# A change to a kernel

A Trainium2 kernel in raw Bass. Each change is traced through the code before it is run; then its result is given, and at the end why.

## The inputs

From the reference program:

~~~python
kernel_name = 'mk_vit_tower_cls_d1_tok_img1024_r4_9eadd8'
~~~

The reference program's inputs, by name, type and shape:

~~~text
x: float32 [8, 256, 256, 1]
cls_tok: float32 [1, 1, 256]
L0_tok_Wa: float32 [1024, 1]
L0_tok_ba: float32 [1]
L0_tok_Wd1: float32 [3072, 3]
L0_tok_bd1: float32 [3]
L0_tok_Wd2: float32 [12288, 3]
L0_tok_bd2: float32 [3]
L0_tok_Wd3: float32 [49152, 3]
L0_tok_bd3: float32 [3]
L0_attn_W_qkv: float32 [4, 256, 3072]
L0_attn_W_r: float32 [4, 256, 1024]
L0_attn_W_o: float32 [4, 1024, 256]
L0_attn_u: float32 [16, 64]
L0_attn_v: float32 [16, 64]
L0_attn_ln1_g: float32 [4, 256]
L0_attn_ln1_b: float32 [4, 256]
L0_attn_W_ff1: float32 [4, 256, 1024]
L0_attn_b_ff1: float32 [4, 1024]
L0_attn_W_ff2: float32 [4, 1024, 256]
L0_attn_b_ff2: float32 [4, 256]
L0_attn_ln2_g: float32 [4, 256]
L0_attn_ln2_b: float32 [4, 256]
L0_ffn_macro_w: float32 [256, 4]
L0_ffn_micro_w: float32 [4, 256, 2]
L0_ffn_gate_w: float32 [8, 256, 512]
L0_ffn_up_w: float32 [8, 256, 512]
L0_ffn_down_w: float32 [8, 512, 256]
~~~

## The kernel

This version passes the check below. Parts that the changes do not touch are left out, as marked.

~~~python
from contextlib import ExitStack
import numpy as np
import concourse.bass as bass
# ... lines 4 to 9 stand in the diff
P = 128
B = 8
IMG = 256
D = IMG
KC = D // P
S = IMG + 1
CLS = IMG
L, H, DH, DF = 4, 16, 64, 1024
HD = H * DH
NP = HD // P
QT = 2
FC = DF // P
EPS = 1e-5
WS = 16.0
NT = B * QT + 1
# ... lines 25 to 30 stand in the diff
SPLIT = 256
G1, B1, G2, B2, BF2, BF1 = 0, 2, 4, 6, 8, 10
PAR_COLS = 18
BF1W = PAR_COLS
PAR_ALL = BF1W + FC
def const_arrays():
    pos = np.arange(S - 1, -1, -1, dtype=np.float32)
    freq = (np.float32(1.0) / np.power(np.float32(10000.0), np.arange(0, D, 2, dtype=np.float32) / np.float32(D))).astype(np.float32)
    ang = pos[:, None] * freq[None, :]
    r = np.concatenate([np.sin(ang), np.cos(ang)], axis=-1).astype(np.float32)
    r = np.concatenate([r[1:], r[:1]], axis=0)
    rT = np.ascontiguousarray(r.T.reshape(KC, P, S).transpose(1, 0, 2))
    p = np.arange(P)
    head = 2 * np.arange(NP)[None, :] + (p[:, None] >= DH)
    hmask = (head[:, :, None] == np.arange(H)[None, None, :]).astype(np.float32)
    sel = np.zeros((P, NP, P), np.float32)
# ... lines 47 to 57 stand in the diff
        bias = sb("gate_bias", [P, 10])
        scale = sb("gate_scale", [P, 10])
        half = sb("half", [P, 2, B, 8, 32])
        det = [sb("det1", [P, B, 3, 128]), sb("det2", [P, B, 3, 32]), sb("det3", [P, B, 3, 8])]
        app = [sb("app1", [P, B, 4, 32]), sb("app2", [P, B, 2, 16]), sb("app3", [P, B, 1, 8])]
        junk = sb("junk", [P, 384])
        part = sb("part", [P, B, 10])
        z = sb("z", [P, B, 10])
        top = sb("top", [P, B, 3])
# ... lines 67 to 70 left out
        xt = sb("xt", [P, NT, D])
        stats = sb("stats", [P, NT, 6])
        mv = sb("mv", [P, NT, 2])
        rstd = sb("rstd", [P, 3, NT])
# ... lines 75 to 77 left out
        cls_row = sb("cls_row", [B, D])
        bank = [ctx.enter_context(nc.psum_tensor(f"ta{i}", [P, 512], F32)) for i in range(8)]
        ident = keep["ident"]
        img_in, wd_in, small_in = sem("img_in"), sem("wd_in"), sem("small_in")
        dve = sem("dve_step")
        const_ok, part_ok, tot_ok, logit_ok, exp_ok, rec_ok = map(sem, (
            "const_ok", "part_ok", "tot_ok", "logit_ok", "exp_ok", "rec_ok"))
        h0_out, h0_in, var_ok, ln_ok, y0_ok, xn_ok = map(sem, (
            "h0_out", "h0_in", "var_ok", "ln_ok", "y0_ok", "xn_ok"))
        tr_ok, hi_ok, lo_ok, hd_out = map(sem, ("tr_ok", "hi_ok", "lo_ok", "hd_out"))
        w_in = [sem("w_in0"), sem("w_in1")]
# ... lines 89 to 94 stand in the diff
            sp.dma_start(img[:, :, :, :], io["x"]).then_inc(img_in, 16)
            for i, n in enumerate(("wd3", "wd2", "wd1")):
                sp.dma_start(wd[i][:, :, :], io[n]).then_inc(wd_in, 16)
            sp.dma_start(wa[:, :], io["wa"]).then_inc(wd_in, 16)
            sp.dma_start(bias[:, :], io["gate_bias"].partition_broadcast(P)).then_inc(wd_in, 16)
            sp.dma_start(ident[:, :], io["c_ident"]).then_inc(small_in, 16)
            sp.dma_start(cls_row[:, :], io["cls_tok"].partition_broadcast(B)).then_inc(small_in, 16)
            for i in range(NW):
                if i >= 2:
                    sp.wait_ge(w_lo, i - 1)
                sp.dma_start(wst[:, i % 2, :].rearrange("p (j c) -> p j c", c=SPLIT),
                             io["w"][0, i * CJ:(i + 1) * CJ].rearrange("j p c -> p j c")).then_inc(w_in[i % 2], 16)
            sp.wait_ge(small_in, 32)
            sp.dma_start(io["h0"][B * IMG:TOKENS, :], cls_row[:, :]).then_inc(h0_out, 16)
# ... lines 109 to 115 left out
            sp.dma_start(xt[:, 0:NT - 1, :], io["h0"][0:B * IMG, :].rearrange("(t p) d -> p t d", p=P)).then_inc(h0_in, 16)
            sp.dma_start(xt[0:B, NT - 1, :], io["h0"][B * IMG:TOKENS, :]).then_inc(h0_in, 16)
            sp.wait_ge(lo_ok, B + 1)
            sp.dma_start(io["hd"].rearrange("b p n -> p b n"), hs[:, :, :, :, :].rearrange("p b t k s -> p b (t k s)")).then_inc(hd_out, 16)
            sp.wait_ge(hd_out, 16)
        @block.gpsimd
        def _(pool):
            pool.memset(ones[:, :], 1.0).then_inc(const_ok, 1)
            for a, b_, v in ((0, 1, -0.125), (1, 4, 0.125), (4, 7, 0.25), (7, 10, 0.5)):
                pool.memset(scale[:, a:b_], v).then_inc(const_ok, 1)
            pool.memset(mv[:, :, :], 1.0).then_inc(const_ok, 1)
        @block.scalar
        def _(act):
            nc.scalar.preload_act_table_set("natural_log_exp_and_others")
            for i in range(NW):
                act.wait_ge(w_in[i % 2], 16 * (i // 2 + 1))
                if i * 2048 >= C_O:
                    act.wait_ge(w_centred, i - C_O // 2048 + 1)
                act.activation(keep["w"][:, 0, i * 2048:(i + 1) * 2048], wst[:, i % 2, :], ACT.Copy, scale=WS).then_inc(w_hi, 1)
            act.wait_ge(logit_ok, 1)
            act.activation(e[:, :, :], z[:, :, :], ACT.Exp).then_inc(exp_ok, 1)
            act.wait_ge(var_ok, 1)
            act.activation(rstd[:, 0, :], rstd[:, 2, :], ACT.Ln).then_inc(ln_ok, 1)
            act.wait_ge(ln_ok, 1)
            act.activation(rstd[:, 1, :], rstd[:, 0, :], ACT.Exp, scale=-0.5).then_inc(y0_ok, 1)
            for b in range(B + 1):
                act.wait_ge(tr_ok, b + 1)
                if b < B:
                    dst, src = hs[:, b, 0, :, 0:IMG], bank[b][:, :].rearrange("p (k s) -> p k s", k=KC)
                else:
                    dst, src = hs[:, :, 0, :, CLS].rearrange("p b k -> p k b"), bank[0][:, 0:KC * B].rearrange("p (k b) -> p k b", k=KC)
                act.activation(dst, src, ACT.Copy).then_inc(hi_ok, 1)
        @block.vector
        def _(v):
            n = [0]
            def step(ins, wait=True):
                ins.then_inc(dve, 1)
                n[0] += 1
                if wait:
                    v.wait_ge(dve, n[0])
            def centre_weights(i):
# ... lines 157 to 160 left out
                v.tensor_tensor(t, t, wmean[:, :].unsqueeze(2).broadcast_to([P, CJ, SPLIT]), ALU.add).then_inc(w_centred, 1)
            def split_weights(i):
# ... lines 163 to 166 left out
                v.scalar_tensor_tensor(keep["w"][:, 1, c], wst[:, i % 2, :], WS, keep["w"][:, 0, c],
                                       ALU.mult, ALU.subtract).then_inc(w_lo, 1)
# ... lines 169 to 191 left out
            v.sem_inc(part_ok, 1)
# ... lines 193 to 200 left out
            v.tensor_tensor(z3, z3, top[:, :, :].unsqueeze(3).broadcast_to([P, B, 3, 3]), ALU.subtract).then_inc(logit_ok, 1)
# ... lines 202 to 248 left out
        def _(pe):
            pe.wait_ge(const_ok, 6)
            pe.wait_ge(part_ok, 1)
            pe.matmul(bank[0][:, 0:B * 10], ones[:, :], part[:, :, :].rearrange("p b m -> p (b m)"), start=True, stop=True).then_inc(tot_ok, 1)
            pe.wait_ge(small_in, 32)
            pe.wait_ge(xn_ok, 1)
            for b in range(B):
                for k in range(KC):
                    for j in range(QT):
                        t = pe.transpose(bank[b][:, (k * QT + j) * P:(k * QT + j + 1) * P], xt[:, QT * b + j, k * P:(k + 1) * P], ident[:, :])
                t.then_inc(tr_ok, 1)
            pe.wait_ge(lo_ok, 1)
            for k in range(KC):
                t = pe.transpose(bank[0][:, k * B:(k + 1) * B], xt[0:B, NT - 1, k * P:(k + 1) * P], ident[0:B, 0:B])
            t.then_inc(tr_ok, 1)
def layer_norm_rows(v, step, x, out, stats, mv, rstd, var_ok, y0_ok):
    rows = lambda t: P if t < NT - 1 else B
    for t in range(NT):
        step(v.bn_stats(stats[0:rows(t), t, :], x[0:rows(t), t, :]), t == NT - 1)
    for t in range(NT):
        step(v.bn_aggr(mv[0:rows(t), t, :], stats[0:rows(t), t, :]), t == NT - 1)
    var, y, y2 = rstd[:, 2, :], rstd[:, 1, :], rstd[:, 0, :]
    step(v.tensor_scalar(var, mv[:, :, 1], EPS, None, ALU.add))
    v.sem_inc(var_ok, 1)
    v.wait_ge(y0_ok, 1)
    step(v.tensor_tensor(y2, y, y, ALU.mult))
    step(v.tensor_tensor(y2, y2, var, ALU.mult))
    step(v.tensor_scalar(y2, y2, -0.5, 1.5, ALU.mult, ALU.add))
    step(v.tensor_tensor(y, y, y2, ALU.mult))
    for t in range(NT):
        step(v.tensor_scalar(out[0:rows(t), t, :], x[0:rows(t), t, :], mv[0:rows(t), t, 0:1], rstd[0:rows(t), 1, t:t + 1],
                             ALU.subtract, ALU.mult), t == NT - 1)
class At:
    def __init__(self, eng, g):
        self.eng, self.g, self.kept = eng, g, {}
    def __call__(self, per, off):
        if isinstance(self.g, int):
            return per * self.g + off
        if per not in self.kept:
            self.kept[per] = self.eng.snap(self.g * per)
        return self.kept[per] + off if off else self.kept[per]
    def put(self, reg, per, off):
        value = self(per, off)
        if isinstance(value, int):
            return value
        self.eng.reg_mov(reg, value)
        return reg
    def prepare(self, *pers):
        for per in pers:
            self(per, 0)
# ... lines 299 to 305 left out
        self.first, self.last, self.last_layer = first, last, last_layer
# ... lines 307 to 328 left out
E_CHUNKS = E_COLS // SPLIT
# ... lines 330 to 343 left out
def attention_stage(nc, io, keep):
    with ExitStack() as ctx:
        sb = lambda n, s, d=F32: ctx.enter_context(nc.sbuf_tensor(n, s, d))
        sem = lambda n: ctx.enter_context(nc.semaphore(n))
        W, ident, hcls = keep["w"], keep["ident"], keep["hcls"]
# ... lines 349 to 352 left out
        hmask = sb("hmask", [P, NP, H])
# ... lines 354 to 372 left out
        nb = sb("nb", [P, QT * H])
# ... lines 374 to 380 left out
        hid = pt[:, 0:4, :, :, :].rearrange("p h t k s -> p (h t k s)").rearrange("p (t f s) -> p t f s", t=2, f=FC)
        pkr = sb("pkr", [P, 2, 2, S], F16)
        sel = sb("sel", [P, NP, P], F16)
# ... lines 384 to 397 left out
        bank = [ctx.enter_context(nc.psum_tensor(f"bk{i}", [P, 512], F32)) for i in range(8)]
# ... lines 399 to 404 left out
        cs_done, s_done, t_done, clst_done, key_done = map(sem, ("cs_done", "s_done", "t_done", "clst_done", "key_done"))
# ... lines 406 to 425 left out
        block = ctx.enter_context(nc.Block())
        TERMS = ((0, 0), (0, 1), (1, 0))
# ... lines 428 to 434 left out
        flat = lambda t: t[:, :, :, :].rearrange("p t k s -> p (t k s)")
        @block.sync
        def _(sp):
# ... lines 438 to 447 left out
            count = sp.alloc_register("sp_count")
            def hold(signal, n):
                if not isinstance(n, int):
                    sp.reg_mov(count, n)
                    n = count
                sp.wait_ge(const_ok, CONST)
                sp.wait_ge(signal, n)
# ... lines 455 to 459 left out
            def stack(at):
                hold(proj_lo, at(16, 16))
                hold(s_done, at(32, 0))
                for a in range(2):
                    rows = slice(64 * a, 64 * a + 64)
# ... lines 465 to 480 left out
            def body(at, l, b, kind):
                at.prepare(2, 4, 8, 16)
                n0 = chunks_before(at, l, kind)
                at1 = At(sp, at.g + 1)
# ... lines 485 to 537 left out
        def _(pool):
            count, count2 = pool.alloc_register("pool_count"), pool.alloc_register("pool_count2")
# ... lines 540 to 609 left out
            def body(at, l, b, kind):
                at1 = At(pool, at.g + 1)
# ... lines 612 to 630 left out
        def _(pe):
            mm = pe.matmul
            count = pe.alloc_register("pe_count")
# ... lines 634 to 645 left out
            def project_v(at, u):
                tt, half = divmod(u, 2)
                c0 = C_QKV + 2 * HD + half * 512
# ... lines 649 to 652 left out
            def class_v():
                for half in range(2):
                    c0 = C_QKV + 2 * HD + half * 512
# ... lines 656 to 687 left out
            first = At(pe, 0)
# ... lines 689 to 698 left out
            def body(at, l, b, kind):
                at1 = At(pe, at.g + 1)
# ... lines 701 to 828 left out
        def _(act):
# ... lines 830 to 865 left out
            first = At(act, 0)
# ... lines 867 to 881 left out
            def body(at, l, b, kind):
                at1, atl, atl1 = At(act, at.g + 1), At(act, l), At(act, l + 1)
                act.wait_ge(sc_ok, at(1, 1))
                act.activation(ec[:, :], ec[:, :], ACT.Exp, bias=nbc[:, 0:1], scale=-1.0, accum_out=sumc[:, 0:1]).then_inc(ec_ok, 1)
                for h in range(H):
                    for qt in range(QT):
                        act.wait_ge(s_ok, at(32, 2 * h + qt + 1))
                        act.activation(E[:, h % 2, qt, :], E[:, h % 2, qt, :], ACT.Exp, bias=nb[:, 2 * h + qt:2 * h + qt + 1],
                                       scale=-1.0, accum_out=sums[:, qt, h:h + 1]).then_inc(e_ok, 1)
# ... lines 891 to 953 left out
        def _(v):
            n = [0]
            count = v.alloc_register("dve_count")
# ... lines 957 to 992 left out
            def class_q(at):
                v.wait_ge(proj_lo, at(16, 16))
                for a in range(2):
                    rows = slice(DH * a, DH * a + DH)
# ... lines 997 to 1007 left out
            first = At(v, 0)
# ... lines 1009 to 1030 left out
            def body(at, l, b, kind):
                at1, atl, atl1 = At(v, at.g + 1), At(v, l), At(v, l + 1)
# ... lines 1033 to 1038 left out
                for h in range(H):
# ... lines 1040 to 1042 left out
                    for qt in range(QT):
# ... lines 1044 to 1046 left out
                        v.tensor_tensor_reduce(E[:, h % 2, qt, :], bank[qt][:, 0:S], cb[:, h, :], -SCORE, 3e38,
                                               ALU.add, ALU.min, nb[:, 2 * h + qt:2 * h + qt + 1]).then_inc(s_ok, 1)
# ... lines 1049 to 1056 left out
                    if h == 3:
                        v.wait_ge(pc_hi, at(1, 1))
                        v.tensor_tensor(pt[:, :, 1, :, CLS], bank[6][:, 0:QT * H].rearrange("p (k h) -> p h k", k=QT),
                                        pt[:, :, 0, :, CLS], ALU.subtract).then_inc(pc_lo, 1)
# ... lines 1061 to 1067 left out
                v.reciprocal(rs[:, :, :], sums[:, :, :]).then_inc(rs_ok, 1)
                v.wait_ge(ec_ok, at(1, 1))
                v.tensor_copy(ecr[:, 0, :], ec[:, CLS:S]).then_inc(rs_ok, 1)
                v.reciprocal(ecr[:, 1, :], sumc[:, :]).then_inc(rs_ok, 1)
                p_part(at, H - 1)
                v.wait_ge(key_hi, at(2, 2))
                v.tensor_tensor(pkr[0:H, 1, :, 0:IMG], bank[6][0:H, :].rearrange("p (t s) -> p t s", t=2),
                                pkr[0:H, 0, :, 0:IMG], ALU.subtract).then_inc(key_lo, 1)
                v.tensor_tensor(pkr[0:H, 1, :, CLS:S], ecr[:, :, :], pkr[0:H, 0, :, CLS:S], ALU.subtract).then_inc(key_lo, 1)
# ... lines 1077 to 1095 left out
                for m in range(KC):
# ... lines 1097 to 1099 left out
                    v.tensor_scalar(x[:, m, :], bank[4 + m][:, 0:S], 1.0 / WS, None, ALU.mult).then_inc(x1_ok, 1)
# ... lines 1101 to 1106 left out
                v.scalar_tensor_tensor(y[:, :], t1[:, :], 1.5, y[:, :], ALU.add, ALU.mult).then_inc(newton1, 1)
# ... lines 1108 to 1115 left out
                for k in range(KC):
                    v.wait_ge(z1_hi, at(2, k + 1))
                    v.scalar_tensor_tensor(hmid[:, 1, k, :], x[:, k, :], par[:, B1 + k:B1 + k + 1], hmid[:, 0, k, :],
                                           ALU.add, ALU.subtract).then_inc(z1_lo, 1)
# ... lines 1120 to 1127 left out
                def hidden_lo(j):
                    v.wait_ge(ff1_hi, at(8, j + 1))
                    if j % 2:
                        v.wait_ge(relu_ok, at(4, j // 2 + 1))
                        v.tensor_tensor(hid[:, 1, j, :], rel[:, 1, :], hid[:, 0, j, :], ALU.subtract).then_inc(ff1_lo, 1)
                    else:
                        v.wait_ge(rel_ok, at(4, j // 2 + 1))
                        v.scalar_tensor_tensor(hid[:, 1, j, :], rel[:, 0, :], 1.0 / WS, hid[:, 0, j, :],
                                               ALU.mult, ALU.subtract).then_inc(ff1_lo, 1)
                for j in range(0, FC, 2):
                    v.wait_ge(ff1_hi, at(8, j + 1))
                    v.wait_ge(ff1_lo, at(8, max(j - 1, 0)))
                    v.tensor_scalar(rel[:, 0, :], bank[FB[j % 3]][:, 0:S], par[:, BF1W + j:BF1W + j + 1], 0.0, ALU.add, ALU.max).then_inc(rel_ok, 1)
# ... lines 1141 to 1145 left out
                for m in range(KC):
                    if m == KC - 1:
                        sum_squares(sq2_ok, at(2, 2), sum2_ok)
                    v.wait_ge(sq2_ok, at(2, m + 1))
                    v.tensor_scalar(x[:, m, :], bank[4 + m][:, 0:S], 1.0 / WS, par[:, BF2 + m:BF2 + m + 1], ALU.mult, ALU.add).then_inc(x2_ok, 1)
            iterations(v, body)
            variance_y(y2_ok, L * B, 7, vy_ok)
def expert_stage(nc, io, keep):
    with ExitStack() as ctx:
        sb = lambda n, s, d=F32: ctx.enter_context(nc.sbuf_tensor(n, s, d))
# ... lines 1156 to 1164 stand in the diff
        rstd = sb("rstd2", [P, 3, NT])
        rw = sb("rw", [P, KC, E_G + E_N])
        rw2 = sb("rw2", [P, 2, KC, E_G + E_N], F16)
        s_ = sb("route_s", [P, NT, E_G + E_N])
# ... lines 1169 to 1227 stand in the diff
            act.wait_ge(var_ok, 1)
            act.activation(rstd[:, 0, :], rstd[:, 2, :], ACT.Ln).then_inc(ln_ok, 1)
            act.wait_ge(ln_ok, 1)
            act.activation(rstd[:, 1, :], rstd[:, 0, :], ACT.Exp, scale=-0.5).then_inc(y0_ok, 1)
            for b in range(B + 1):
                act.wait_ge(tr_done, b + 1)
# ... lines 1234 to 1259 stand in the diff
            def step(ins, wait=True):
                ins.then_inc(dve, 1)
                n[0] += 1
# ... lines 1263 to 1272 stand in the diff
                if b < B:
                    r = y[:, QT * b:QT * b + QT, :]
                    src = bank[b][:, :].rearrange("p (j d) -> p j d", j=QT)
                else:
# ... lines 1277 to 1284 stand in the diff
                src, dst = images(b)
                v.tensor_tensor(dst(1), src, dst(0), ALU.subtract).then_inc(xt_lo, 1)
            v.wait_ge(rexp_ok, 2)
# ... lines 1288 to 1341 stand in the diff
            pe.wait_ge(identh_ok, 1)
            pe.wait_ge(ha_in, 16)
            for b in range(B + 1):
                if b == B:
                    pe.wait_ge(h1_ok, 1)
                for j in range(QT if b < B else 1):
                    for k in range(KC):
                        for t in range(2):
                            lhs = ha[:, b, t, k, j * P:(j + 1) * P] if b < B else ha[:, :, t, k, CLS]
                            out = bank[b % B][0:P if b < B else B, j * D + k * P:j * D + (k + 1) * P]
# ... lines 1352 to 1354 left out
            for b in range(B):
                for k in range(KC):
                    for j in range(QT):
                        r = pe.transpose(bank[b][:, (k * QT + j) * P:(k * QT + j + 1) * P], xn[:, QT * b + j, k * P:(k + 1) * P], ident[:, :])
                r.then_inc(tr_done, 1)
            pe.wait_ge(xt_lo, 1)
            for k in range(KC):
                r = pe.transpose(bank[0][:, k * B:(k + 1) * B], xn[0:B, NT - 1, k * P:(k + 1) * P], ident[0:B, 0:B])
            r.then_inc(tr_done, 1)
            pe.wait_ge(xt_lo, B + 1)
            n = E_G + E_N
            for t in range(NT):
# ... lines 1367 to 1410 stand in the diff
        sb = lambda n, s, d=F32: ctx.enter_context(nc.sbuf_tensor(n, s, d))
        keep = {"ident": sb("ident", [P, P])}
        with ExitStack() as inner:
            keep["w"] = inner.enter_context(nc.sbuf_tensor("w_sb", [P, 2, W_COLS], F16))
            keep["hcls"] = inner.enter_context(nc.sbuf_tensor("hcls", [P, 2, KC, B], F16))
            token_stage(nc, io, keep)
            attention_stage(nc, io, keep)
        expert_stage(nc, io, keep)
def laid_out(i):
    g = lambda n: np.asarray(i[n])
# ... lines 1421 to 1447 left out
    io = {n[3:-5]: nc.dram_tensor(n, a.shape, mybir.dt.from_np(a.dtype), kind="ExternalInput").ap() for n, a in arrays.items()}
# ... lines 1449 to 1451 left out
~~~

## The check

Each version is built for the chip and then run in the instruction-level simulator with its race detector on. The run must end, and the outputs must be finite and agree with the reference within bounds. A version can fail by a data race, a semaphore race, a deadlock, NaN or inf, wrong values, a read of memory that it has not written, or a refusal by the build. The simulator fills memory that was never written with NaN and refuses most reads of bytes that still belong to an earlier tile.

## Change 1, to the kernel above

~~~diff
--- before.py
+++ after.py
@@ -4,6 +4,7 @@
 from concourse import mybir
 F32 = mybir.dt.float32
 F16 = mybir.dt.float16
+I32 = mybir.dt.int32
 ALU = mybir.AluOpType
 ACT = mybir.ActivationFunctionType
 AX = mybir.AxisListType
@@ -25,6 +26,8 @@
 E_N, E_F, E_G, E_K = 8, 512, 4, 2
 EFC = E_F // P
 TOKENS = B * S
+SLOT_TILES = (TOKENS + E_G * (P - 1)) // P
+ROW = D + E_K
 C_QKV, C_R, C_1, C_O, C_2 = 0, 6144, 8192, 10240, 12288
 W_COLS = 14336
 E_COLS = 3072
@@ -47,11 +50,17 @@
     for c in range(NP):
         for m in range(P):
             sel[2 * c + (m >= DH), c, m] = 1.0
-    return {"c_rT": rT, "c_hmask": hmask, "c_sel": sel, "c_ident": np.eye(P, dtype=np.float32)}
+    upper = (p[:, None] < p[None, :]).astype(np.float32)
+    steps = np.concatenate([P * np.arange(NT), np.arange(SLOT_TILES)]).astype(np.float32)
+    row_on = (p[:, None] < B).astype(np.float32)
+    return {"c_upper": upper, "c_steps": steps, "c_row_on": row_on, "c_rT": rT, "c_hmask": hmask, "c_sel": sel, "c_ident": np.eye(P, dtype=np.float32)}
 def token_stage(nc, io, keep):
     with ExitStack() as ctx:
         sb = lambda n, s, d=F32: ctx.enter_context(nc.sbuf_tensor(n, s, d))
-        sem = lambda n: ctx.enter_context(nc.semaphore(n))
+        used = []
+        def sem(n):
+            used.append(ctx.enter_context(nc.semaphore(n)))
+            return used[-1]
         img = sb("img", [P, B, 8, 64])
         wd = [sb("wd_l1", [P, 384, 3]), sb("wd_l2", [P, 96, 3]), sb("wd_l3", [P, 24, 3])]
         wa = sb("wa", [P, 8])
@@ -89,6 +98,7 @@
         w_hi, w_lo, w_centred = map(sem, ("w_hi", "w_lo", "w_centred"))
         NW = W_COLS // 2048
         CJ = 2048 // SPLIT
+        ctx.callback(clear, nc, used)
         block = ctx.enter_context(nc.Block())
         @block.sync
         def _(sp):
@@ -1156,9 +1166,15 @@
         sem = lambda n: ctx.enter_context(nc.semaphore(n))
         ident = keep["ident"]
         ident_h = sb("ident_h", [P, P], F16)
+        upper = sb("upper", [P, P])
+        upper_h = sb("upper_h", [P, P], F16)
+        ones_h = sb("ones_h", [P, P], F16)
+        steps = sb("steps", [P, NT + SLOT_TILES])
+        row_on = sb("row_on", [P, 1])
         ha = sb("ha", [P, B, 2, KC, S], F16)
         y = sb("y_rows", [P, NT, D])
-        xn = sb("xn_rows", [P, NT, D])
+        xn = sb("xn_rows", [P, NT, ROW])
+        back = xn
         xT = sb("xT_cols", [P, 2, KC, TOKENS], F16)
         stats = sb("stats2", [P, NT, 6])
         mv = sb("mv2", [P, NT, 2])
@@ -1169,59 +1185,117 @@
         top = sb("route_top", [P, NT, 1])
         val = sb("route_val", [P, NT, 1])
         eq = sb("route_eq", [P, NT, E_G])
+        eq_h = sb("route_eq_h", [P, NT, E_G], F16)
         rem = sb("route_rem", [P, NT, 1])
         pair_sum = sb("route_pair", [P, NT, E_G])
-        wgt = sb("route_w", [P, E_N, NT])
-        we = sb("we_sb", [P, 2, E_CHUNKS, 2, SPLIT], F16)
-        gs = sb("gate_silu", [P, 2, 512])
-        hf = sb("hidden_f", [P, 2, 512])
-        hd = sb("hidden", [P, 2, 2, EFC, 512], F16)
-        hc = sb("hidden_cls", [P, 2, EFC, B], F16)
+        share = sb("route_share", [P, NT, E_G, E_K])
+        total = sb("slot_total", [P, NT, E_G])
+        upto = sb("slot_upto", [P, 2, NT, E_G])
+        cmp = sb("slot_cmp", [P, E_G, SLOT_TILES])
+        tiles_n = sb("slot_tiles", [P, E_G])
+        end = sb("slot_end", [P, E_G])
+        base = sb("slot_base", [P, E_G])
+        place = sb("slot_place", [P, NT, E_G])
+        slot_f = sb("slot_f", [P, NT])
+        slot = sb("slot", [P, NT], I32)
+        group_f = sb("group_f", [P, SLOT_TILES])
+        group = sb("group", [P, SLOT_TILES], I32)
+        zero = sb("zero_row", [P, ROW])
+        we = sb("we_sb", [P, E_N, E_CHUNKS, 2, SPLIT], F16)
+        xs = sb("xs", [P, 2, ROW])
+        xt = sb("xt_slots", [P, 2, 2, KC, P], F16)
+        ys = sb("ys", [P, 2, D])
+        gs = sb("gate_silu", [P, E_K, E_F])
+        hf = sb("hidden_f", [P, E_K, E_F])
+        hid = sb("hidden", [P, E_K, 2, E_F], F16)
         bank = [ctx.enter_context(nc.psum_tensor(f"ex{i}", [P, 512], F32)) for i in range(8)]
-        ha_in, h0_in, rw_in = map(sem, ("ha_in", "h0_in3", "rw_in"))
-        we_in = [sem("we_in0"), sem("we_in1")]
+        ha_in, h0_in, rw_in, we_in, zeros_in = map(sem, ("ha_in", "h0_in3", "rw_in", "we_in", "zeros_in"))
+        scattered, out_done = map(sem, ("scattered", "out_done"))
+        gathered = [sem(f"gathered{i}") for i in range(B + 1)]
+        xs_in, ys_out = [sem("xs_in0"), sem("xs_in1")], [sem("ys_out0"), sem("ys_out1")]
         zero_ok, identh_ok, res_done, h1_ok, var_ok, y0_ok, ln_ok, xn_ok = map(sem, (
             "zero_ok", "identh_ok", "res_done", "h1_ok", "var_ok3", "y0_ok3", "ln_ok3", "xn_ok3"))
-        tr_done, xt_hi, xt_lo, route_done, rexp_ok, route_ok, dve = map(sem, (
-            "tr_done", "xt_hi", "xt_lo", "route_done", "rexp_ok", "route_ok", "dve_step3"))
-        gu_done, silu_ok, hf_ok, h_hi, h_lo, dn_done, acc_ok, out_done = map(sem, (
-            "gu_done", "silu_ok", "hf_ok", "h_hi", "h_lo", "dn_done", "acc_ok", "out_done"))
+        tr_done, xt_hi, xt_lo, route_done, rexp_ok, dve = map(sem, (
+            "tr_done", "xt_hi", "xt_lo", "route_done", "rexp_ok", "dve_step3"))
+        eq_ok, rank_done, slot_ok, weights_ok = map(sem, ("eq_ok", "rank_done", "slot_ok", "weights_ok"))
+        x_done, x_hi, x_lo, down_done, y_ok, added = map(sem, ("x_done", "x_hi", "x_lo", "down_done", "y_ok", "added"))
+        per_expert = lambda n: [sem(f"{n}{k}") for k in range(E_K)]
+        gu_done, silu_ok, h_ok, t_done, hid_hi, hid_lo = map(per_expert, ("gu_done", "silu_ok", "h_ok", "ht_done", "hid_hi", "hid_lo"))
         TERMS = ((0, 0), (0, 1), (1, 0))
-        GATE, UP, DOWN = 0, 1024, 2048
-        BLOCKS = [(i * 512, 512) for i in range(4)] + [(B * IMG, B)]
-        PER = len(BLOCKS) * EFC
+        GATE, UP, DOWN = 0, 1024 // SPLIT, 2048 // SPLIT
+        ZEROS = 4
+        FCH = E_F // SPLIT
         cols = lambda t: slice(t * P, (t + 1) * P) if t < NT - 1 else slice(B * IMG, TOKENS)
         rows = lambda t: P if t < NT - 1 else B
-        ORDER = (("h", 0), ("h", 1), ("d", 0), ("h", 2), ("d", 1), ("h", 3), ("h", 4), ("d", 2), ("d", 3), ("d", 4))
-        tiles = lambda n: range(4 * n, 4 * n + 4) if n < 4 else (NT - 1,)
         block = ctx.enter_context(nc.Block())
         def images(b):
             if b < B:
                 return bank[b][:, :].rearrange("p (k s) -> p k s", k=KC), (lambda t: xT[:, t, :, b * IMG:(b + 1) * IMG])
             return bank[0][:, 0:KC * B].rearrange("p (k b) -> p k b", k=KC), (lambda t: xT[:, t, :, B * IMG:TOKENS])
-        def hidden(nb, t, f):
-            return hd[:, nb % 2, t, f, :] if nb < 4 else hc[:, t, f, :]
+        def slot_tiles(eng, tile):
+            with eng.Fori(0, SLOT_TILES // 2 - 1) as i:
+                for parity in range(2):
+                    tile(At(eng, eng.snap(i * 2 + parity)), parity, False)
+            for parity in range(2):
+                tile(At(eng, SLOT_TILES - 2 + parity), parity, parity == 1)
         @block.sync
         def _(sp):
+            count = sp.alloc_register("sp_count3")
             sp.dma_start(ha[:, :, :, :, :].rearrange("p b t k s -> p b (t k s)"), io["hd"].rearrange("b p n -> p b n")).then_inc(ha_in, 16)
             sp.dma_start(y[:, 0:NT - 1, :], io["h0"][0:B * IMG, :].rearrange("(t p) d -> p t d", p=P)).then_inc(h0_in, 16)
             sp.dma_start(y[0:B, NT - 1, :], io["h0"][B * IMG:TOKENS, :]).then_inc(h0_in, 16)
             sp.dma_start(rw[:, :, :], io["rw"]).then_inc(rw_in, 16)
+            sp.dma_start(upper[:, :], io["c_upper"]).then_inc(rw_in, 16)
+            sp.dma_start(steps[:, :], io["c_steps"].partition_broadcast(P)).then_inc(rw_in, 16)
+            sp.dma_start(row_on[:, :], io["c_row_on"]).then_inc(rw_in, 16)
+            sp.wait_ge(zero_ok, ZEROS)
+            sp.dma_start(io["xs"].rearrange("(j p) c -> p j c", p=P), zero[:, :].unsqueeze(1).broadcast_to([P, SLOT_TILES, ROW])).then_inc(zeros_in, 16)
             for e in range(E_N):
-                if e >= 2:
-                    sp.wait_ge(dn_done, NT * (e - 1))
-                sp.dma_start(we[:, e % 2, :, :, :].rearrange("p j t c -> p j (t c)"),
-                             io["we_split"][e * E_CHUNKS:(e + 1) * E_CHUNKS].rearrange("j p t c -> p j (t c)")).then_inc(we_in[e % 2], 16)
+                sp.dma_start(we[:, e, :, :, :].rearrange("p j t c -> p j (t c)"),
+                             io["we_split"][e * E_CHUNKS:(e + 1) * E_CHUNKS].rearrange("j p t c -> p j (t c)")).then_inc(we_in, 16)
+            def hold(signal, n):
+                if not isinstance(n, int):
+                    sp.reg_mov(count, n)
+                    n = count
+                sp.wait_ge(zero_ok, ZEROS)
+                sp.wait_ge(signal, n)
+            def load(j, parity):
+                sp.dma_start(xs[:, parity, :], io["xs"][bass.ds(j * P, P), :]).then_inc(xs_in[parity], 16)
+            def tile(at, parity, last):
+                hold(y_ok, at(1, 1))
+                sp.dma_start(io["ys"][bass.ds(at(P, 0), P), :], ys[:, parity, :]).then_inc(ys_out[parity], 16)
+                if not isinstance(at.g, int):
+                    hold(x_done, at(1, 1))
+                    hold(h_ok[1], at(1, 1))
+                    load(at(1, 2), parity)
+            sp.wait_ge(scattered, 16 * NT)
+            for j in range(2):
+                load(j, j)
+            slot_tiles(sp, tile)
             for b in range(B):
-                sp.wait_ge(acc_ok, NT * (E_N - 1) + QT * (b + 1))
+                sp.wait_ge(added, QT * (b + 1))
                 sp.dma_start(io["out"][b, 1:S, :].rearrange("(j p) d -> p j d", p=P), y[:, QT * b:QT * b + QT, :]).then_inc(out_done, 16)
-            sp.wait_ge(acc_ok, NT * E_N)
+            sp.wait_ge(added, NT)
             sp.dma_start(io["out"][:, 0, :], y[0:B, NT - 1, :]).then_inc(out_done, 16)
             sp.wait_ge(out_done, 16 * (B + 1))
         @block.gpsimd
         def _(pool):
             pool.memset(mv[:, :, :], 1.0).then_inc(zero_ok, 1)
             pool.memset(s_[:, :, :], 0.0).then_inc(zero_ok, 1)
+            pool.memset(zero[:, :], 0.0).then_inc(zero_ok, 1)
+            pool.memset(ones_h[:, :], 1.0).then_inc(zero_ok, 1)
+            pool.wait_ge(zeros_in, 16)
+            pool.wait_ge(slot_ok, 1)
+            pool.wait_ge(weights_ok, 1)
+            for t in range(NT):
+                r = rows(t)
+                pool.indirect_dma_start(io["xs"], bass.IndirectOffsetOnAxis(slot[0:r, t:t + 1], 0), xn[0:r, t, :], None).then_inc(scattered, 16)
+            pool.wait_ge(scattered, 16 * NT)
+            for i in range(2):
+                pool.wait_ge(ys_out[i], 16 * SLOT_TILES // 2)
+            for t in range(NT):
+                r = rows(t)
+                pool.indirect_dma_start(back[0:r, t, 0:D], None, io["ys"], bass.IndirectOffsetOnAxis(slot[0:r, t:t + 1], 0)).then_inc(gathered[t // QT], 16)
         @block.scalar
         def _(act):
             nc.scalar.preload_act_table_set("natural_log_exp_and_others")
@@ -1234,26 +1308,33 @@
                 src, dst = images(b)
                 act.activation(dst(0), src, ACT.Copy).then_inc(xt_hi, 1)
             act.wait_ge(route_done, 1)
-            act.wait_ge(zero_ok, 2)
+            act.wait_ge(zero_ok, ZEROS)
             n = E_G + E_N
             act.activation(s_[:, 0:NT - 1, :], bank[1][:, 0:(NT - 1) * n].rearrange("p (t n) -> p t n", n=n), ACT.Exp, scale=-1.0 / WS).then_inc(rexp_ok, 1)
             act.activation(s_[0:B, NT - 1, :], bank[1][0:B, (NT - 1) * n:NT * n], ACT.Exp, scale=-1.0 / WS).then_inc(rexp_ok, 1)
             nc.scalar.preload_act_table(ACT.Silu)
-            def expert(at):
-                i = 0
-                for kind, nb in ORDER:
-                    if kind == "d":
-                        continue
-                    w = BLOCKS[nb][1]
-                    for f in range(EFC):
-                        act.wait_ge(gu_done, at(PER, i + 1))
-                        act.activation(gs[:, f % 2, 0:w], bank[f % 2][:, 0:w], ACT.Silu, scale=1.0 / WS).then_inc(silu_ok, 1)
-                        act.wait_ge(hf_ok, at(PER, i + 1))
-                        act.activation(hidden(nb, 0, f), hf[:, f % 2, 0:w], ACT.Copy).then_inc(h_hi, 1)
-                        i += 1
-            with act.Fori(0, E_N // 2) as ep:
-                for eo in range(2):
-                    expert(At(act, act.snap(ep * 2 + eo)))
+            def rows_hi(at, parity):
+                act.wait_ge(x_done, at(1, 1))
+                act.activation(xt[:, parity, 0, :, :].rearrange("p k s -> p (k s)"), bank[7][:, 0:D], ACT.Copy).then_inc(x_hi, 1)
+            def silu(at, k):
+                act.wait_ge(gu_done[k], at(1, 1))
+                act.wait_ge(h_ok[k], at(1, 0))
+                act.activation(gs[:, k, :], bank[2 * k][:, :], ACT.Silu, scale=1.0 / WS).then_inc(silu_ok[k], 1)
+            def hidden_hi(at, k):
+                act.wait_ge(t_done[k], at(1, 1))
+                act.activation(hid[:, k, 0, :], bank[4 + k][:, :], ACT.Copy).then_inc(hid_hi[k], 1)
+            def tile(at, parity, last):
+                at1 = At(act, at.g + 1)
+                if not last:
+                    rows_hi(at1, 1 - parity)
+                silu(at, 1)
+                hidden_hi(at, 0)
+                if not last:
+                    silu(at1, 0)
+                hidden_hi(at, 1)
+            rows_hi(At(act, 0), 0)
+            silu(At(act, 0), 0)
+            slot_tiles(act, tile)
         @block.vector
         def _(v):
             n = [0]
@@ -1263,10 +1344,11 @@
                 if wait:
                     v.wait_ge(dve, n[0])
             v.tensor_copy(ident_h[:, :], ident[:, :]).then_inc(identh_ok, 1)
-            v.wait_ge(rw_in, 16)
+            v.wait_ge(rw_in, 16 * 4)
             step(v.tensor_scalar(rw[:, :, :], rw[:, :, :], WS, None, ALU.mult))
             step(v.tensor_copy(rw2[:, 0, :, :], rw[:, :, :]))
             step(v.tensor_tensor(rw2[:, 1, :, :], rw[:, :, :], rw2[:, 0, :, :], ALU.subtract))
+            step(v.tensor_copy(upper_h[:, :], upper[:, :]))
             v.wait_ge(h0_in, 32)
             for b in range(B + 1):
                 v.wait_ge(res_done, b + 1)
@@ -1277,8 +1359,8 @@
                     r, src = y[0:B, NT - 1, :], bank[0][0:B, 0:D]
                 v.tensor_tensor(r, src, r, ALU.add).then_inc(h1_ok, 1)
             v.wait_ge(h1_ok, B + 1)
-            v.wait_ge(zero_ok, 2)
-            layer_norm_rows(v, step, y, xn, stats, mv, rstd, var_ok, y0_ok)
+            v.wait_ge(zero_ok, ZEROS)
+            layer_norm_rows(v, step, y, xn[:, :, 0:D], stats, mv, rstd, var_ok, y0_ok)
             v.sem_inc(xn_ok, 1)
             for b in range(B + 1):
                 v.wait_ge(xt_hi, b + 1)
@@ -1288,54 +1370,92 @@
             step(v.tensor_scalar(s_[:, :, :], s_[:, :, :], 1.0, None, ALU.add))
             step(v.reciprocal(s_[:, :, :], s_[:, :, :]))
             g, m = s_[:, :, 0:E_G], s_[:, :, E_G:].rearrange("p t (g e) -> p t g e", e=E_K)
-            step(v.tensor_reduce(top[:, :, :], g, AX.X, ALU.max))
-            step(v.tensor_tensor(eq[:, :, :], g, top[:, :, :].broadcast_to([P, NT, E_G]), ALU.is_equal), False)
-            step(v.tensor_scalar(val[:, :, :], top[:, :, :], 1e-9, None, ALU.add))
-            step(v.reciprocal(val[:, :, :], val[:, :, :]), False)
+            step(v.tensor_reduce(top[:, :, :], g, AX.X, ALU.max), False)
             step(v.memset(rem[:, :, :], 1.0))
-            step(v.tensor_tensor(val[:, :, :], val[:, :, :], top[:, :, :], ALU.mult))
-            step(v.tensor_scalar(val[:, :, :], val[:, :, :], 1.0 / WS, None, ALU.mult))
+            step(v.tensor_tensor(eq[:, :, :], g, top[:, :, :].broadcast_to([P, NT, E_G]), ALU.is_equal))
             for i in range(E_G):
                 step(v.tensor_tensor(eq[:, :, i:i + 1], eq[:, :, i:i + 1], rem[:, :, :], ALU.mult))
                 step(v.tensor_tensor(rem[:, :, :], rem[:, :, :], eq[:, :, i:i + 1], ALU.subtract))
+            step(v.tensor_scalar(eq[:, NT - 1, :], eq[:, NT - 1, :], row_on[:, 0:1], None, ALU.mult))
+            v.tensor_copy(eq_h[:, :, :], eq[:, :, :]).then_inc(eq_ok, 1)
+            v.wait_ge(rank_done, 1)
+            tg = lambda bk: bank[bk][:, 0:NT * E_G].rearrange("p (t g) -> p t g", g=E_G)
+            step(v.tensor_copy(total[:, :, :], tg(3)), False)
+            step(v.tensor_copy(upto[:, 0, :, :], tg(3)))
+            now, reach = 0, 1
+            while reach < NT:
+                a, b_ = upto[:, now, :, :], upto[:, 1 - now, :, :]
+                step(v.tensor_copy(b_[:, 0:reach, :], a[:, 0:reach, :]), False)
+                step(v.tensor_tensor(b_[:, reach:NT, :], a[:, reach:NT, :], a[:, 0:NT - reach, :], ALU.add))
+                now, reach = 1 - now, 2 * reach
+            upto_n = upto[:, now, :, :]
+            step(v.tensor_tensor(cmp[:, :, 0:NT], upto_n[:, NT - 1, :].unsqueeze(2).broadcast_to([P, E_G, NT]),
+                                 steps[:, 0:NT].unsqueeze(1).broadcast_to([P, E_G, NT]), ALU.is_gt))
+            step(v.tensor_reduce(tiles_n[:, :], cmp[:, :, 0:NT], AX.X, ALU.add))
+            step(v.tensor_copy(end[:, 0:1], tiles_n[:, 0:1]))
+            for i in range(1, E_G):
+                step(v.tensor_tensor(end[:, i:i + 1], end[:, i - 1:i], tiles_n[:, i:i + 1], ALU.add))
+            step(v.tensor_tensor(base[:, :], end[:, :], tiles_n[:, :], ALU.subtract))
+            step(v.tensor_scalar(base[:, :], base[:, :], float(P), None, ALU.mult))
+            step(v.tensor_tensor(place[:, :, :], tg(2), upto_n, ALU.add))
+            step(v.tensor_tensor(place[:, :, :], place[:, :, :], total[:, :, :], ALU.subtract))
+            step(v.tensor_tensor(place[:, :, :], place[:, :, :], base[:, :].unsqueeze(1).broadcast_to([P, NT, E_G]), ALU.add))
+            step(v.tensor_tensor(place[:, :, :], place[:, :, :], eq[:, :, :], ALU.mult))
+            step(v.tensor_reduce(slot_f[:, :], place[:, :, :], AX.X, ALU.add))
+            step(v.tensor_copy(slot[:, :], slot_f[:, :]))
+            step(v.tensor_tensor(cmp[:, 0:E_G - 1, :], steps[:, NT:].unsqueeze(1).broadcast_to([P, E_G - 1, SLOT_TILES]),
+                                 end[:, 0:E_G - 1].unsqueeze(2).broadcast_to([P, E_G - 1, SLOT_TILES]), ALU.is_ge))
+            step(v.tensor_reduce(group_f[:, :], cmp[:, 0:E_G - 1, :].rearrange("p g j -> p j g"), AX.X, ALU.add))
+            step(v.tensor_copy(group[:, :], group_f[:, :]))
+            v.sem_inc(slot_ok, 1)
+            step(v.tensor_scalar(val[:, :, :], top[:, :, :], 1e-9, None, ALU.add))
+            step(v.reciprocal(val[:, :, :], val[:, :, :]))
+            step(v.tensor_tensor(val[:, :, :], val[:, :, :], top[:, :, :], ALU.mult))
             step(v.tensor_tensor(eq[:, :, :], eq[:, :, :], val[:, :, :].broadcast_to([P, NT, E_G]), ALU.mult))
             step(v.tensor_reduce(pair_sum[:, :, :], m, AX.X, ALU.add))
             step(v.tensor_scalar(pair_sum[:, :, :], pair_sum[:, :, :], 1e-9, None, ALU.add))
             step(v.reciprocal(pair_sum[:, :, :], pair_sum[:, :, :]))
             step(v.tensor_tensor(eq[:, :, :], eq[:, :, :], pair_sum[:, :, :], ALU.mult))
             for i in range(E_K):
-                out = wgt[:, :, :].rearrange("p (g e) t -> p e t g", e=E_K)[:, i]
-                step(v.tensor_tensor(out, m[:, :, :, i], eq[:, :, :], ALU.mult))
-            v.sem_inc(route_ok, 1)
-            def expert(at, e):
-                v.wait_ge(acc_ok, at(NT, 0))
-                i = j = 0
-                for kind, nb in ORDER:
-                    if kind == "h":
-                        w = BLOCKS[nb][1]
-                        if nb < 2:
-                            v.wait_ge(dn_done, at(NT, 0))
-                        elif nb < 4:
-                            v.wait_ge(dn_done, at(NT, 4 * (nb - 1)))
-                        for f in range(EFC):
-                            v.wait_ge(silu_ok, at(PER, i + 1))
-                            v.wait_ge(h_lo, at(PER, max(i - 1, 0)))
-                            v.scalar_tensor_tensor(hf[:, f % 2, 0:w], bank[2 + f % 2][:, 0:w], 1.0 / WS, gs[:, f % 2, 0:w],
-                                                   ALU.mult, ALU.mult).then_inc(hf_ok, 1)
-                            v.wait_ge(h_hi, at(PER, i + 1))
-                            v.tensor_tensor(hidden(nb, 1, f), hf[:, f % 2, 0:w], hidden(nb, 0, f), ALU.subtract).then_inc(h_lo, 1)
-                            i += 1
-                    else:
-                        for t in tiles(nb):
-                            v.wait_ge(dn_done, at(NT, j + 1))
-                            r = rows(t)
-                            v.scalar_tensor_tensor(y[0:r, t, :], bank[4 + j % 4][0:r, 0:D], wgt[0:r, e, t:t + 1], y[0:r, t, :],
-                                                   ALU.mult, ALU.add).then_inc(acc_ok, 1)
-                            j += 1
-            with v.Fori(0, E_N // 2) as ep:
-                for eo in range(2):
-                    e = v.snap(ep * 2 + eo)
-                    expert(At(v, e), e)
+                step(v.tensor_tensor(share[:, :, :, i], m[:, :, :, i], eq[:, :, :], ALU.mult))
+            for i in range(E_K):
+                step(v.tensor_reduce(xn[:, :, D + i], share[:, :, :, i], AX.X, ALU.add))
+            v.sem_inc(weights_ok, 1)
+            def rows_lo(at, parity):
+                v.wait_ge(x_hi, at(1, 1))
+                v.tensor_tensor(xt[:, parity, 1, :, :].rearrange("p k s -> p (k s)"), bank[7][:, 0:D],
+                                xt[:, parity, 0, :, :].rearrange("p k s -> p (k s)"), ALU.subtract).then_inc(x_lo, 1)
+            def hidden(at, parity, k):
+                v.wait_ge(silu_ok[k], at(1, 1))
+                v.wait_ge(t_done[k], at(1, 0))
+                v.scalar_tensor_tensor(hf[:, k, :], bank[2 * k + 1][:, :], xs[:, parity, D + k:D + k + 1], gs[:, k, :],
+                                       ALU.mult, ALU.mult).then_inc(h_ok[k], 1)
+            def hidden_lo(at, k):
+                v.wait_ge(hid_hi[k], at(1, 1))
+                v.tensor_tensor(hid[:, k, 1, :], bank[4 + k][:, :], hid[:, k, 0, :], ALU.subtract).then_inc(hid_lo[k], 1)
+            def tile(at, parity, last):
+                at1 = At(v, at.g + 1)
+                if not last:
+                    rows_lo(at1, 1 - parity)
+                hidden(at, parity, 1)
+                hidden_lo(at, 0)
+                if not last:
+                    hidden(at1, 1 - parity, 0)
+                hidden_lo(at, 1)
+                if isinstance(at.g, int):
+                    stored = 16 * (at.g // 2)
+                else:
+                    stored = at(8, -8 * parity)
+                v.wait_ge(ys_out[parity], stored)
+                v.wait_ge(down_done, at(1, 1))
+                v.tensor_scalar(ys[:, parity, :], bank[6][:, 0:D], 1.0 / (WS * WS), None, ALU.mult).then_inc(y_ok, 1)
+            rows_lo(At(v, 0), 0)
+            hidden(At(v, 0), 0, 0)
+            slot_tiles(v, tile)
+            for t in range(NT):
+                r = rows(t)
+                v.wait_ge(gathered[t // QT], 16 * (QT if t < NT - 1 else 1))
+                v.tensor_tensor(y[0:r, t, :], y[0:r, t, :], back[0:r, t, 0:D], ALU.add).then_inc(added, 1)
         @block.tensor
         def _(pe):
             mm = pe.matmul
@@ -1367,44 +1487,77 @@
                 for i, (k, a, m) in enumerate((k, a, m) for k in range(KC) for a in range(2) for m in range(2)):
                     r = mm(bank[1][0:rows(t), t * n:(t + 1) * n], xT[:, m, k, cols(t)], rw2[:, a, k, :], start=i == 0, stop=i == 7)
             r.then_inc(route_done, 1)
-            pe.wait_ge(rexp_ok, 2)
-            pe.wait_ge(route_ok, 1)
-            def expert(at, eo, loads):
-                pe.wait_ge(we_in[eo], loads)
-                i = j = 0
-                for kind, nb in ORDER:
-                    if kind == "h":
-                        c0, w = BLOCKS[nb]
-                        for f in range(EFC):
-                            pe.wait_ge(hf_ok, at(PER, max(i - 1, 0)))
-                            for base, bk in ((GATE, f % 2), (UP, 2 + f % 2)):
-                                for q, (k, (a, m)) in enumerate((k, t) for k in range(KC) for t in TERMS):
-                                    c = base + k * E_F + f * P
-                                    r = mm(bank[bk][:, 0:w], we[:, eo, c // SPLIT, a, c % SPLIT:c % SPLIT + P], xT[:, m, k, c0:c0 + w], start=q == 0, stop=q == 5)
-                            r.then_inc(gu_done, 1)
-                            i += 1
-                    else:
-                        last_h = 4 * (nb + 1) if nb < 4 else PER
-                        pe.wait_ge(h_lo, at(PER, last_h))
-                        for ti, t in enumerate(tiles(nb)):
-                            pe.wait_ge(acc_ok, at(NT, max(j - 3, 0)))
-                            r0 = rows(t)
-                            s0 = slice(ti * P, ti * P + r0)
-                            for q, (f, (a, m)) in enumerate((f, tm) for f in range(EFC) for tm in TERMS):
-                                c = DOWN + f * D
-                                r = mm(bank[4 + j % 4][0:r0, 0:D], hidden(nb, m, f)[:, s0], we[:, eo, c // SPLIT, a, :],
-                                       start=q == 0, stop=q == EFC * 3 - 1)
-                            r.then_inc(dn_done, 1)
-                            j += 1
-            with pe.Fori(0, E_N // 2) as ep:
-                for eo in range(2):
-                    expert(At(pe, pe.snap(ep * 2 + eo)), eo, pe.snap(ep * 16 + 16))
+            pe.wait_ge(zero_ok, ZEROS)
+            pe.wait_ge(eq_ok, 1)
+            flat = eq_h[:, :, :].rearrange("p t g -> p (t g)")
+            mm(bank[2][:, 0:NT * E_G], upper_h[:, :], flat, start=True, stop=True)
+            mm(bank[3][:, 0:NT * E_G], ones_h[:, :], flat, start=True, stop=True).then_inc(rank_done, 1)
+            def chosen(at):
+                j = at(1, 0)
+                return pe.value_load(group[0:1, bass.ds(j, 1)] if not isinstance(j, int) else group[0:1, j:j + 1], min_val=0, max_val=E_G - 1)
+            def transpose_rows(at, parity, loads):
+                pe.wait_ge(xs_in[parity], loads)
+                pe.wait_ge(x_lo, at(1, 0))
+                for k in range(KC):
+                    r = pe.transpose(bank[7][:, k * P:(k + 1) * P], xs[:, parity, k * P:(k + 1) * P], ident[:, :])
+                r.then_inc(x_done, 1)
+            def gate_up(at, parity, k, g):
+                if k == 0:
+                    pe.wait_ge(x_lo, at(1, 1))
+                pe.wait_ge(h_ok[k], at(1, 0))
+                for first, bk in ((GATE, 2 * k), (UP, 2 * k + 1)):
+                    for i, (q, (a, m)) in enumerate((q, t) for q in range(KC) for t in TERMS):
+                        w = we[:, bass.ds(g * E_K + k, 1), first + q * FCH:first + (q + 1) * FCH, a, :]
+                        r = mm(bank[bk][:, :], xt[:, parity, m, q, :], w.rearrange("p e j c -> p (e j) c"), start=i == 0, stop=i == 5)
+                r.then_inc(gu_done[k], 1)
+            def transpose_hidden(at, k):
+                pe.wait_ge(h_ok[k], at(1, 1))
+                pe.wait_ge(hid_lo[k], at(1, 0))
+                for f in range(EFC):
+                    r = pe.transpose(bank[4 + k][:, f * P:(f + 1) * P], hf[:, k, f * P:(f + 1) * P], ident[:, :])
+                r.then_inc(t_done[k], 1)
+            def down(at, k, g):
+                pe.wait_ge(hid_lo[k], at(1, 1))
+                if k == 0:
+                    pe.wait_ge(y_ok, at(1, 0))
+                for i, (f, (a, m)) in enumerate((f, t) for f in range(EFC) for t in TERMS):
+                    w = we[:, bass.ds(g * E_K + k, 1), DOWN + f, a, :].rearrange("p e c -> p (e c)")
+                    r = mm(bank[6][:, 0:D], hid[:, k, m, f * P:(f + 1) * P], w, start=k + i == 0, stop=(k == E_K - 1 and i == EFC * 3 - 1))
+                if k == E_K - 1:
+                    r.then_inc(down_done, 1)
+            def tile(at, parity, last):
+                g = chosen(at)
+                at1 = At(pe, at.g + 1)
+                if not last:
+                    g1 = chosen(at1)
+                    loads = 16 * ((at.g + 1) // 2 + 1) if isinstance(at.g, int) else at(8, 16 + 8 * parity)
+                    transpose_rows(at1, 1 - parity, loads)
+                gate_up(at, parity, 1, g)
+                transpose_hidden(at, 0)
+                if not last:
+                    gate_up(at1, 1 - parity, 0, g1)
+                transpose_hidden(at, 1)
+                down(at, 0, g)
+                down(at, 1, g)
+            pe.wait_ge(we_in, 16 * E_N)
+            pe.wait_ge(slot_ok, 1)
+            transpose_rows(At(pe, 0), 0, 16)
+            gate_up(At(pe, 0), 0, 0, chosen(At(pe, 0)))
+            slot_tiles(pe, tile)
+def clear(nc, semaphores):
+    with nc.Block() as block:
+        @block.gpsimd
+        def _(pool):
+            for s in semaphores:
+                pool.sem_clear(s)
 def vit_tower(nc, io):
     half = lambda n, s: nc.dram_tensor(n, s, F16, kind="Internal").ap()
     io["hd"] = half("hd_dram", [B, P, 2 * KC * S])
     io["w_split"] = half("w_split_dram", [L, P, 2, W_COLS])
     io["we_split"] = half("we_split_dram", [E_N * E_CHUNKS, P, 2, SPLIT])
     io["cc"] = nc.dram_tensor("cc_dram", [H * S], F32, kind="Internal").ap()
+    io["xs"] = nc.dram_tensor("xs_dram", [SLOT_TILES * P, ROW], F32, kind="Internal").ap()
+    io["ys"] = nc.dram_tensor("ys_dram", [SLOT_TILES * P, D], F32, kind="Internal").ap()
     io["vbd"] = half("vbd_dram", [B, VBD_IMAGE])
     io["h0"] = nc.dram_tensor("h0_dram", [TOKENS, D], F32, kind="Internal").ap()
     with ExitStack() as ctx:
~~~

### Trace

1. The diff in order.
 - New `I32`, `SLOT_TILES`, `ROW = 258`; `const_arrays` gains `c_upper`, `c_steps`, `c_row_on`.
 - `token_stage`: semaphores are listed in `used`; `ctx.callback(clear, ...)` comes before the Block.
 - `expert_stage` tensors: `xn` widened to ROW with alias `back`, routing arrays, `we` holding all eight experts, `xs`, `xt`, `ys`, `gs`, `hf`, `hid`, and new semaphores.
 - Sync: zero fill, weight loads, slot-tile loads and stores, outputs.
 - Gpsimd: four memsets, 17 scatters, 17 gathers.
 - Scalar, vector and tensor: a per-slot-tile pipeline replaces the loop over experts; banks 0-7.
 - New `clear`, and DRAM tensors `xs` and `ys`.

2. Clear. ExitStack unwinds in reverse: the Block closes, `clear` opens its own Block, and only then are PSUM and semaphores released. Can an increment arrive late? The printed DMA tail ends in `sp.wait_ge(hd_out, 16)`, and `h0_in` feeds the rows that precede it. The clear lies between two blocks, so no wait in either stage overlaps it. The omitted token lines leave no visible unawaited DMA.

3. Sizes. NT=17, TOKENS=2056, and (2056+508)//128 = 20. Four groups can need at most floor(2564/128) = 20 tiles, so every slot is below 2560. The loop `Fori(0, 9)` gives tiles 0..17, then constants 18 and 19.

4. SBUF in bytes: small constants 1944 with ident, `ha` 16448, `y` 17408, `xn` 17544, `xT` 16448, `we` 8*12*2*256*2 = 98304, tile buffers 2064+2048+2048+3*4096 = 18448, the rest about 5800. The sum is about 194000 or less, against about 212,800 usable. It fits.

5. Routing. `upper[k,m] = k<m` as stationary gives the rank within a tile; ones give the tile total. The scan uses reach 1,2,4,8,16, alternating halves of `upto`; each addition is followed by a wait covering the copy before it. Place = rank + inclusive - total + base, masked by `eq`. `tiles_n` counts t with n > 128t, which is ceil(n/128); 2056 > 2048 gives 17. Tail rows 8..127 are zeroed through `row_on`, and `s_` was memset. Group j = number of `end[0:3]` at or below j, hence 0..3, in the `value_load` range. All are small integers, exact in fp32, and 0/1 in fp16 is exact.

6. Are the constants there first? `rw_in` receives four increments and the vector waits `16 * 4`. `upper_h` is stepped before `eq_ok`; `ones_h` is covered by PE's `zero_ok` 4. PE overwrites bank 2 only in `gate_up(…,1)`, after `slot_ok`; the vector's `tg(2)` read precedes that increment. Bank 1 was read before `rexp_ok`, which also precedes it.

7. DRAM `xs`. Zero fill -> `zeros_in` -> pool wait -> scatters -> `scattered` 272 = 16*17 -> SP loads. The shared count is awaited only at its full total. Slots are unique, meeting the Trainium skill's DMA rule for scatter indices. `weights_ok` orders the two share columns. Padding rows stay zero, so their weights and outputs are zero, not NaN.

8. Load counts. For g=2i, `at(8,16)` = 16i+16, the (i+1)th load of parity 1. For g=2i+1, 8g+24 = 16i+32, load i+2 of parity 0. At g=18 the integer form is 16*(19//2+1) = 160, the tenth. SP loads g+2 up to 19. Correct.

9. Is `xs[parity]` overwritten early? SP waits `x_done` g+1 and `h_ok[1]` g+1. The read of column D+0 sits in `hidden(g,0)`; `y_ok` g+1 depends on `down_done`, `hid_lo[0]`, `t_done[0]`, and so `h_ok[0]` g+1. Closed.

10. PSUM. Bank 7: ACT reads, then `x_hi`, DVE reads, then `x_lo`; the next transpose waits `x_lo` at g. Banks 2k and 2k+1: PE waits `h_ok[k]` g; the silu read precedes it. Banks 4+k: ACT, then DVE, then `hid_lo[k]`. Bank 6: `y_ok` g before the first matmul; start is only at k+i==0 and nothing else starts in that bank before stop.

11. SBUF reuse. `xt[parity]` for g+2 is written after `x_done` g+3, whose transposes are issued after `gate_up(g,1)`; the Trainium skill's TensorE page says MATMULs complete in program order. `hid[k]` for g+1 is written after `t_done[k]` g+2, issued after down(g). `gs[k]` is guarded by `h_ok[k]`, and `hf[k]` by `t_done[k]` g.

12. Deadlock. Tile g: PE runs T(g+1), GU(g,1), TH(g,0), GU(g+1,0), TH(g,1), D0, D1. ACT runs rows(g+1), silu(g,1), hi(g,0), silu(g+1,0), hi(g,1). DVE has the matching order, then `ys`. At g=0 each wait is met by an earlier entry. T(2) needs load 2, issued after `y_ok` 1, which tile 0 finishes. Middle g=9 needs load 10, issued in SP tile 8. In tile 19 nothing looks ahead.

13. Stores and gathers. `stored` = 8g-8*parity = 16*(g//2): the earlier stores of that parity. The pool waits 16*20//2 = 160 on each, ten stores, and then gathers into `back`; the scatter's reads of `xn` were awaited. `gathered[0..7]` reach 32 and `gathered[8]` 16, as the vector expects. `added` gates outputs at 2(b+1), then 17.

14. Scale and layout. Up carries WS, silu is divided, down carries another WS, and `1/(WS*WS)` removes both; dropping `1/WS` from `val` agrees. Chunks GATE 0, UP 4, DOWN 8 with FCH=2 match the old column formula. Moving operand [P,2,256] feeds 512 output columns: one bank. Whether the builder objects to the differing ranks is not shown; the element counts agree.

15. The riskiest new access is the reload of `xs[parity]` against the share reads, closed by `hold(h_ok[1], at(1, 1))` with `y_ok`. Residual risk lies in the builder's handling of register-indexed operands and in the clear. No fault follows from the printed lines, so a pass is forecast.

Verdict before the run: it passes the check (chance of passing: 77 in 100).

### Result

The version passed the check.

## Why change 1 passed

A near version failed with a semaphore race:

~~~text
SemaphoreRace: DVE (I-14551) waits for semaphore $228 gathered0 >= 16, which can be met by Pool (I-14101) (incremented it to 16) and also by Pool (I-14137) (incremented it to 64): on hardware the wait may pass after either.
~~~

From that version to this one:

~~~diff
--- before.py
+++ after.py
@@ -1212,5 +1212,5 @@
         ha_in, h0_in, rw_in, we_in, zeros_in = map(sem, ("ha_in", "h0_in3", "rw_in", "we_in", "zeros_in"))
         scattered, out_done = map(sem, ("scattered", "out_done"))
-        gathered_by = [sem(f"gathered{i}") for i in range(4)]
+        gathered = [sem(f"gathered{i}") for i in range(B + 1)]
         xs_in, ys_out = [sem("xs_in0"), sem("xs_in1")], [sem("ys_out0"), sem("ys_out1")]
         zero_ok, identh_ok, res_done, h1_ok, var_ok, y0_ok, ln_ok, xn_ok = map(sem, (
@@ -1296,5 +1296,5 @@
             for t in range(NT):
                 r = rows(t)
-                pool.indirect_dma_start(back[0:r, t, 0:D], None, io["ys"], bass.IndirectOffsetOnAxis(slot[0:r, t:t + 1], 0)).then_inc(gathered_by[t % 4], 16)
+                pool.indirect_dma_start(back[0:r, t, 0:D], None, io["ys"], bass.IndirectOffsetOnAxis(slot[0:r, t:t + 1], 0)).then_inc(gathered[t // QT], 16)
         @block.scalar
         def _(act):
@@ -1455,5 +1455,5 @@
             for t in range(NT):
                 r = rows(t)
-                v.wait_ge(gathered_by[t % 4], 16 * (t // 4 + 1))
+                v.wait_ge(gathered[t // QT], 16 * (QT if t < NT - 1 else 1))
                 v.tensor_tensor(y[0:r, t, :], y[0:r, t, :], back[0:r, t, 0:D], ALU.add).then_inc(added, 1)
         @block.tensor
~~~

Seventeen gathers go out from Pool with no wait between them, so they are in flight together. The fragile place is how their completions are counted. `gathered[t // QT]` gives semaphores 0 to 7 two gathers each and semaphore 8 one. The vector waits for `16 * (QT if t < NT - 1 else 1)`: 32 for both tiles of a pair, 16 for the last tile. Each wait asks for the full total its semaphore ever reaches, so no subset of increments can meet it.

The near version used `gathered_by[t % 4]`. Semaphore 0 then collected gathers 0, 4, 8, 12 and 16, up to 80, while the vector waited for 16, 32 and so on. The message names `gathered0 >= 16`, met by the increment to 16 and also by the one to 64, which is the fourth of that semaphore in count (t = 12 in issue order). The deciding rule comes from the message, and the Trainium skill's DMA page agrees: increments from DMAs in flight on a shared semaphore can fill a partial count before the earlier transfer has landed. The tensor add would then read `back` rows not yet gathered. Other shared counts of unordered DMAs, such as `rw_in` at `16 * 4`, `we_in` at `16 * E_N` and `scattered` at `16 * NT`, are likewise awaited only at their totals.

The trace in hindsight. The forecast was right. Step 13 holds the deciding numbers: `gathered[0..7]` at 32 and `gathered[8]` at 16 are the totals of two gathers and one. It matches the counts but does not say that a smaller threshold would race; step 7 states that idea only for `scattered`. Step 15 put the main risk on the reload of `xs`, not on the gathers. The result settles, for the build and the simulator, step 14's doubt about operand ranks and step 15's about register-indexed operands and the clear. Step 2 rests partly on left-out token lines. Chip behaviour is not run.

To carry over. Where a change issues several DMAs with no wait between them on one semaphore, check that every wait on it asks for the total of all increments that may be in flight, and not for a running count per transfer.
